# A change to a kernel

A Trainium2 kernel in raw Bass. Each change is traced through the code before it is run; then its result is given, and at the end why.

## The inputs

From the reference program:

~~~python
kernel_name = 'mk_adaln_attn_ffn_d1_seqx_r8_1b65b6'
~~~

The reference program's inputs, by name, type and shape:

~~~text
x: float32 [4, 256, 128]
cond_1024: float32 [4, 128]
L0_cond_w_q: float32 [128, 128]
L0_cond_b_q: float32 [128]
L0_cond_w_k: float32 [128, 128]
L0_cond_b_k: float32 [128]
L0_cond_w_v: float32 [128, 128]
L0_cond_b_v: float32 [128]
L0_cond_w_o: float32 [128, 128]
L0_cond_b_o: float32 [128]
L0_cond_w_f1: float32 [128, 512]
L0_cond_b_f1: float32 [512]
L0_cond_w_f2: float32 [512, 128]
L0_cond_b_f2: float32 [128]
L0_cond_w_ada: float32 [128, 768]
L0_cond_b_ada: float32 [768]
L0_attn_W_dq: float32 [128, 32]
L0_attn_W_uq: float32 [32, 128]
L0_attn_W_dkv: float32 [128, 32]
L0_attn_W_uk: float32 [32, 128]
L0_attn_W_uv: float32 [32, 128]
L0_attn_W_o: float32 [128, 128]
L0_cond2_Wx: float32 [128, 512]
L0_cond2_Wh: float32 [128, 512]
L0_cond2_b: float32 [512]
L0_ffn_w1: float32 [128, 512]
L0_ffn_b1: float32 [512]
L0_ffn_w2: float32 [512, 128]
L0_ffn_b2: float32 [128]
~~~

## The kernel

This version passes the check below. Parts that the changes do not touch are left out, as marked.

~~~python
import math
from contextlib import ExitStack
import concourse.bass as bass
from concourse import mybir
ALU = mybir.AluOpType
ACT = mybir.ActivationFunctionType
AX = mybir.AxisListType
F32 = mybir.dt.float32
F16 = mybir.dt.float16
BF16 = mybir.dt.bfloat16
B, S, D, H = 4, 256, 128, 16
HD = D // H
FF = 512
P = 128
HALVES = S // P
TILES = B * HALVES
GROUP = 4
NG = H // GROUP
FC = FF // P
VP = 32
LN_EXP = "natural_log_exp_and_others"
TANH_EXP = "exp_and_others"
EPS = 1e-7
MAX_TANH_ARG = 1.0 - 1e-5
CLIP = math.atanh(0.9999899864196777)
LN_EPS = 1e-6
TINY = EPS * EPS
SERIES_TO = 0.25
def _beta(a, b):
    return math.exp(math.lgamma(a) + math.lgamma(b) - math.lgamma(a + b))
HEADS_UP = _beta(HD / 2, 0.5) / _beta(D / 2, 0.5)
SCALE = 1.0 / math.sqrt(HD)
MASKED = -1e30
QK_SCALE = 1024.0
SLOTS = 4
(X_SQ, ARG, IS_SMALL, LN_MINUS, LN_PLUS, N_SQ, ALPHA, V_FACTOR, NORM_SQ, U_NORM,
 XY, TANH_N, Y_FACTOR, Y_SQ, X_WEIGHT, U_WEIGHT, DENOM, F1_FACTOR, ROOT, NEWTON, GUARDED) = range(21)
SMALL_COLS = 21
STEPS = 32
CHUNKS = S // STEPS
GW = 4 * B
H_SCALE = 4096.0
W_SCALE = 16.0
A_SCALE = H_SCALE * W_SCALE
BF16_PARTS = 3
BIAS_ROWS = BF16_PARTS * 4
def adaln_attention_lstm_ffn(nc, x, cond, w_q, b_q, w_k, b_k, w_v, b_v, w_o, b_o, w_f1, b_f1, w_f2, b_f2,
                             w_ada, b_ada, W_dq, W_uq, W_dkv, W_uk, W_uv, W_o, Wx, Wh, b_g, w1, b1, w2, b2, out):
    with ExitStack() as ctx:
        def sb(name, shape, dt=F32):
            return ctx.enter_context(nc.sbuf_tensor(name, shape, dt))
        def ps(name, shape, dt=F32):
            return ctx.enter_context(nc.psum_tensor(name, shape, dt))
        def sem(name):
            return ctx.enter_context(nc.semaphore(name))
        ident = sb("ident", [P, P])
# ... lines 57 to 78 left out
        wx = sb("wx", [P, 4, D])
        wh = sb("wh", [P, 4, D])
        bg = sb("bg", [1, 4, D])
        bg_rows = sb("bg_rows", [BIAS_ROWS, D], BF16)
        gate_cols = sb("gate_cols", [BIAS_ROWS, STEPS * GW], BF16)
        wox = sb("wox", [P, 4, D])
        wha = sb("wha", [P, 4, D], F16)
        whb = sb("whb", [P, 4, D], F16)
# ... lines 87 to 112 left out
        oTs = sb("oTs", [P, 2, S])
# ... lines 114 to 116 left out
        st6 = sb("st6", [P, TILES, 6])
        mv = sb("mv", [P, TILES, 2])
        nq = sb("nq", [P, 3, 3 * TILES])
        hn_x = tb[:].rearrange("p t n -> p (t n)")[:, 0:3 * TILES * H]
        hn_t = tb[:].rearrange("p t n -> p (t n)")[:, 512:512 + 3 * TILES * H]
        mx = sb("mx", [P, 2, GROUP])
        pt_mla = q_sq[:].rearrange("p a t h d -> p (a t h d)")[:, 1024:2048].rearrange("p (a n) -> p a n", a=2)
        q_tm_flat = q_tm[:].rearrange("p a t h d -> p (a t h d)")
        wdT = q_tm_flat[0:64, 0:P]
        woT = q_tm_flat[:, 0:P]
        bg_parts = p_mla[0:1].rearrange("p a n -> p (a n)").bitcast(BF16)[:, 0:BIAS_ROWS * D].rearrange("p (r n) -> p r n", n=D)
        gates = sb("gates", [P, 2, 5 * B])
        so = sb("so", [P, 2, B])
        pr = sb("pr", [P, 2, 2 * B])
        th = sb("th", [P, 2, B])
        ha = sb("ha", [P, 2, B], F16)
        hb = sb("hb", [P, 2, B], F16)
        h0 = sb("h0", [P, B])
        hist = v_tm[:].rearrange("p t n -> p (t n)").rearrange("p (t b) -> p t b", b=B)
        gel = ta[:].rearrange("p (a f) n -> p a f n", a=2)
        o_sb = tb[:, 0:2, :]
        xT = x1_tm[:].rearrange("p t n -> p (t n)")
        oT = qT[:].rearrange("p t n -> p (t n)")
        bank = ps("bank", [P, 8, 512])
        ld_x = sem("ld_x")
        ld_ada = sem("ld_ada")
        ld_qkv = sem("ld_qkv")
        ld_cff = sem("ld_cff")
        ld_mla = sem("ld_mla")
# ... lines 146 to 149 left out
        dve = sem("dve_chain")
# ... lines 151 to 217 left out
        mo_copied = sem("mo_copied")
        mo_turned = sem("mo_turned")
        mo_normed = sem("mo_normed")
# ... lines 221 to 223 left out
        bias_ready = sem("bias_ready")
        wo_turned = sem("wo_turned")
        woT_ready = sem("woT_ready")
        wox_mm = sem("wox_mm")
        wox_ready = sem("wox_ready")
        x_turned = sem("x_turned")
        xT_ready = sem("xT_ready")
        w_ready = sem("w_ready")
        h_ready = sem("h_ready")
        hb_ready = sem("hb_ready")
        hist_ready = sem("hist_ready")
        gates_mm = sem("gates_mm")
        gates_act = sem("gates_act")
        c_new = sem("c_new")
        th_act = sem("th_act")
        p_ready = sem("p_ready")
        ff_mm = sem("ff_mm")
        gel_ready = sem("gel_ready")
        y_mm = sem("y_mm")
        y_ready = sem("y_ready")
        stored = [sem("stored_even"), sem("stored_odd")]
        block = ctx.enter_context(nc.Block())
        qk_f = q_tm[:].rearrange("p a t h d -> p (a t h) d")
        def doubled(a):
            return a.unsqueeze(2).to_broadcast([P, TILES * H, 2, HD])
        x_tiles = x.rearrange("b (h p) d -> p (b h) d", p=P)
        x_steps = x.rearrange("b (c t) d -> b t c d", t=STEPS)
        out_steps = out.rearrange("b (c t) d -> c t b d", t=STEPS)
        def row(a):
            return a.rearrange("(a n) -> a n", a=1)
        def spread(a, n=P):
            return row(a).partition_broadcast(n).rearrange("p a n -> p (a n)")
        def column(a, c):
            return a.rearrange("(c p) -> p c", c=c)
        def flat(a):
            return a.rearrange("p t n -> p (t n)")
        UNITS = [(0, g, b, 0) for g in range(NG) for b in range(B)]
        UNITS += [(1, g, b, i) for g in range(NG) for b in range(B) for i in range(2)]
        GROUPS = [(half, g, b) for half in range(HALVES) for g in range(NG) for b in range(B)]
        FIRST_UNITS = B * NG
        SECOND_UNITS = 2 * B * NG
        ADA_PARTS = ((0, 2 * D), (2 * D, 6 * D))
        INPUTS_AT = {STEPS - 4: (0, 3), STEPS - 3: (3, 6), STEPS - 2: (6, 9)}
        free_steps = [t for t in range(S) if t % STEPS not in INPUTS_AT]
        slot_of = {t: divmod(i, 3) for i, t in enumerate(free_steps)}
        NO_SLOT = (S, 0)
        TAIL_FROM = free_steps[3 * (SECOND_UNITS + 3) + 2]
        FFN_FROM = S // 2
        FFN_EVERY = 16
        PIECES = [(c, 0, P) for c in range(CHUNKS - 1)] + [(CHUNKS - 1, 0, P - VP), (CHUNKS - 1, P - VP, P)]
        LAST = len(PIECES) - 1
        FFN_STEPS = [FFN_FROM + FFN_EVERY * c for c in range(CHUNKS - 1)] + [S - VP // B]
        ffn_of = {t0 + i: (p, i) for p, t0 in enumerate(FFN_STEPS) for i in range(min(FFN_EVERY, S - t0))}
        NO_PIECE = (LAST, S)
        def group_of(m):
            return m if m < FIRST_UNITS else FIRST_UNITS + (m - FIRST_UNITS) // 2
        def last_unit(g):
            return g if g < FIRST_UNITS else FIRST_UNITS + 2 * (g - FIRST_UNITS) + 1
        def blocks(m):
            half, g, b, i = UNITS[m]
            if half == 0:
                return [(GROUP * g + j, j, 0) for j in range(GROUP)]
            return [(GROUP * g + 2 * i + j, 2 * i + j, kc) for j in range(2) for kc in range(2)]
# ... lines 287 to 289 left out
        def _(sp):
# ... lines 291 to 316 left out
            for w_s, w_d in ((wx, Wx), (wh, Wh)):
                src = w_d.rearrange("k (g n) -> k g n", g=4)
                sp.dma_start(w_s[:, 0, :], src[:, 2, :]).then_inc(ld_rnn, 16)
                sp.dma_start(w_s[:, 1:3, :], src[:, 0:2, :]).then_inc(ld_rnn, 16)
                sp.dma_start(w_s[:, 3, :], src[:, 3, :]).then_inc(ld_rnn, 16)
            bsrc = row(b_g).rearrange("a (g n) -> a g n", g=4)
            sp.dma_start(bg[:, 0, :], bsrc[:, 2, :]).then_inc(ld_rnn, 16)
            sp.dma_start(bg[:, 1:3, :], bsrc[:, 0:2, :]).then_inc(ld_rnn, 16)
            sp.dma_start(bg[:, 3, :], bsrc[:, 3, :]).then_inc(ld_rnn, 16)
            sp.dma_start(w1s[:], w1).then_inc(ld_rnn, 16)
            sp.dma_start(b1s[:], column(b1, FC), allow_slow_non_contiguous=True).then_inc(ld_rnn, 16)
            sp.dma_start(w2s[:], w2.rearrange("(c p) d -> p c d", p=P)).then_inc(ld_rnn, 16)
            sp.dma_start(b2s[:], row(b2)).then_inc(ld_rnn, 16)
# ... lines 330 to 332 left out
            for g in range(NG):
                sp.wait_ge(qT_ready, g + 1)
                for j in range(GROUP):
                    rows = slice(SLOTS * HD * j, SLOTS * HD * (j + 1))
                    sp.dma_start(q_slab[rows, GROUP * g + j, :], qS[rows, g, :]).then_inc(slab_group[g], 16)
            sp.wait_ge(bias_part, 2 * BF16_PARTS - 1)
            sp.dma_start(bg_rows[:], bg_parts).then_inc(bias_ready, 16)
            sp.wait_ge(zeros, 3)
            sp.wait_ge(mq_ready, 2)
            for h in range(H):
                sp.dma_start(qz[h * HD:(h + 1) * HD, h, :], flat(qT[h * HD:(h + 1) * HD])).then_inc(qz_group[h // GROUP], 16)
            for p, (c, a, z) in enumerate(PIECES):
                sp.wait_ge(y_ready, p + 1)
# ... lines 346 to 349 left out
        def _(pool):
            nc.gpsimd.memset(ident[:], 0.0).then_inc(consts, 1)
            nc.gpsimd.memset(mask[:], 0.0).then_inc(consts, 1)
            nc.gpsimd.memset(gate_cols[:], 0.0).then_inc(consts, 1)
            nc.gpsimd.memset(ones[:], 1.0).then_inc(consts, 1)
            pool.wait_ge(consts, 4)
            nc.gpsimd.affine_select(out=ident[:], in_=ident[:], compare_op=ALU.not_equal, fill=1.0, base=0,
                                    pattern=[[-1, P]], channel_multiplier=1).then_inc(consts, 1)
            nc.gpsimd.affine_select(out=mask[:], in_=mask[:], compare_op=ALU.is_ge, fill=MASKED, base=0,
                                    pattern=[[0, GROUP], [-1, P]], channel_multiplier=1).then_inc(consts, 1)
            pool.wait_ge(consts, 5)
            nc.gpsimd.tensor_copy(identb[:], ident[:]).then_inc(consts, 1)
            nc.gpsimd.tensor_copy(identh[:], ident[:]).then_inc(consts, 1)
            nc.gpsimd.memset(vaug[:], 0.0).then_inc(vaug_zero, 1)
            pool.wait_ge(vaug_zero, 1)
            nc.gpsimd.memset(vaug[:, :, :, HD:HD + 1], HEADS_UP).then_inc(zeros, 1)
            nc.gpsimd.memset(q_slab, 0.0).then_inc(zeros, 1)
            for i in range(BF16_PARTS):
                nc.gpsimd.affine_select(out=gate_cols[:], in_=gate_cols[:], compare_op=ALU.not_equal, fill=1.0, base=-4 * i,
                                        pattern=[[0, STEPS], [-1, 4], [0, B]], channel_multiplier=1).then_inc(consts, 1)
                pool.wait_ge(consts, 9 + i)
            pool.wait_ge(score_mm, 2 * B * NG)
# ... lines 372 to 386 left out
        def _(act):
            act.dma_start(x_tm[:], x_tiles).then_inc(ld_x, 16)
            taken = [0, 0, 0]
            def col(k):
                return small[:, k, :]
            def root(a, y):
                taken[0] += 1
                act.wait_ge(roots_in, taken[0])
                nc.scalar.activation(y, a, ACT.Ln).then_inc(act_ch, 1)
                taken[1] += 1
                act.wait_ge(act_ch, taken[1])
                nc.scalar.activation(y, y, ACT.Exp, scale=-0.5).then_inc(roots_out, 1)
            def squared(src):
                for k in range(2):
                    taken[2] += 1
                    act.wait_ge(sq_in, taken[2])
                    ts = slice(TILES // 2 * k, TILES // 2 * (k + 1))
                    nc.scalar.activation(flat(tb[:, ts]), flat(src[:, ts]), ACT.Square).then_inc(sq_out, 1)
            def front_roots(k):
                root(col(ARG), col(ROOT))
                act.wait_ge(ratio_ready, k)
                nc.scalar.activation(col(LN_PLUS), col(ARG), ACT.Ln, bias=1.0)
                nc.scalar.activation(col(LN_MINUS), col(ARG), ACT.Ln, bias=1.0, scale=-1.0).then_inc(ln_ready, 1)
                root(col(ARG), col(ROOT))
            def join_roots(k):
                squared(ta)
                root(col(GUARDED), col(NORM_SQ))
                squared(ta)
                root(col(GUARDED), col(Y_FACTOR))
                nc.scalar.preload_act_table_set(TANH_EXP)
                act.wait_ge(tanh_in, k)
                nc.scalar.activation(col(TANH_N), col(U_NORM), ACT.Tanh).then_inc(tanh_out, 1)
            nc.scalar.preload_act_table_set(LN_EXP)
            front_roots(1)
# ... lines 421 to 435 left out
            for g in range(NG):
                act.wait_ge(q_turned, g + 1)
                nc.scalar.activation(qS[:, g, :], bank[:, NG + g, :].bitcast(F16), ACT.Copy).then_inc(qT_ready, 1)
            for w in range(2 * B * NG):
                act.wait_ge(score_mm, w + 1)
# ... lines 441 to 443 left out
                nc.scalar.activation(p_cond[w % 6], bank[:, 2 * pair:2 * pair + 2, :].rearrange("p k n -> p (k n)"),
                                     ACT.Exp, scale=SCALE / QK_SCALE ** 2).then_inc(exp_done, 1)
            for k in range(2):
                act.wait_ge(oT_mm, k + 1)
# ... lines 448 to 455 left out
            for w in (wx, bg):
                for g0, g1, f in ((0, 3, .5), (3, 4, 1.)):
                    nc.scalar.mul(w[:, g0:g1, :], w[:, g0:g1, :], A_SCALE * f).then_inc(w_ready, 1)
            for g0, g1, f in ((0, 3, .5), (3, 4, 1.)):
                nc.scalar.mul(wh[:, g0:g1, :], wh[:, g0:g1, :], W_SCALE * f).then_inc(w_ready, 1)
            act.wait_ge(w_ready, 6)
            nc.scalar.activation(wha[:].rearrange("p g n -> p (g n)"), wh[:].rearrange("p g n -> p (g n)"), ACT.Copy).then_inc(w_ready, 1)
            nc.scalar.mul(h0[:], condT[:], H_SCALE).then_inc(w_ready, 1)
            nc.scalar.preload_act_table_set(LN_EXP)
            front_roots(2)
# ... lines 466 to 477 left out
            act.wait_ge(wox_mm, 1)
            nc.scalar.activation(wox[:].rearrange("p g n -> p (g n)"), bank[:, 5, :], ACT.Copy).then_inc(wox_ready, 1)
            for k in range(2):
                act.wait_ge(co_turned, k + 1)
# ... lines 482 to 485 left out
            for k in range(2):
                act.wait_ge(x_turned, k + 1)
                nc.scalar.activation(xT[:, 512 * k:512 * k + 512], bank[:, k, :], ACT.Copy).then_inc(xT_ready, 1)
            def m_exp(m):
                act.wait_ge(mx_ready, m + 1)
                if m >= 2:
                    act.wait_ge(mt_mm, m - 1)
                n = P * (UNITS[m][0] + 1)
                for j in range(512 // n):
                    ins = nc.scalar.activation(p_mla[:, m % 2, j * n:(j + 1) * n], bank[:, m % 2, j * n:(j + 1) * n],
                                               ACT.Exp, bias=mx[:, m % 2, j:j + 1])
                ins.then_inc(mp_ready, 1)
            for m in range(FIRST_UNITS):
                m_exp(m)
            def gelu(p):
                c, a, z = PIECES[p]
                act.wait_ge(ff_mm, p + 1)
                if 2 <= p < LAST:
                    act.wait_ge(y_mm, p - 1)
                for f in range(FC):
                    nc.scalar.activation(gel[:, c % 2, f, a:z], bank[:, c % 2, f * P + a:f * P + z], ACT.Gelu,
                                         scale=1.0 / H_SCALE, bias=b1s[:, f:f + 1]).then_inc(gel_ready, 1)
            def act_jobs(t):
                m, w = slot_of.get(t, NO_SLOT)
                if w == 0 and 1 <= m <= SECOND_UNITS:
                    yield lambda: m_exp(FIRST_UNITS + m - 1)
                p, i = ffn_of.get(t, NO_PIECE)
                if i == 2:
                    yield lambda: gelu(p)
            for t in range(S):
                k = t % 2
                src = bank[:, 6 + (t // STEPS) % 2, (t % STEPS) * GW:(t % STEPS + 1) * GW]
                if t == 0:
                    act.wait_ge(c_new, 1)
                act.wait_ge(gates_mm, t + 1)
                nc.scalar.activation(gates[:, k, 0:GW], src, ACT.Tanh, scale=1.0 / A_SCALE).then_inc(gates_act, 1)
                act.wait_ge(c_new, t + 2)
                nc.scalar.activation(th[:, k, :], gates[:, 1 - k, 4 * B:5 * B], ACT.Tanh, scale=0.5).then_inc(th_act, 1)
                for job in act_jobs(t):
                    job()
            gelu(LAST)
        @block.vector
        def _(vec):
            counts = {}
            def go(ins, signal=None):
                s = dve if signal is None else signal
                ins.then_inc(s, 1)
                counts[id(s)] = counts.get(id(s), 0) + 1
                return s
            def done(s=dve):
                vec.wait_ge(s, counts[id(s)])
            def step(ins, signal=None):
                done(go(ins, signal))
            V = nc.vector
            def wide(a):
                return a.unsqueeze(2).to_broadcast([P, TILES, D])
            def statistics(src):
                for t in range(TILES):
                    go(V.bn_stats(st6[:, t, :], src[:, t, :]))
                done()
                for t in range(TILES):
                    go(V.bn_aggr(mv[:, t, :], st6[:, t, :]))
                done()
# ... lines 549 to 555 left out
            for k, (a, z) in enumerate(ADA_PARTS):
                vec.wait_ge(ada_mm, k + 1)
                V.tensor_tensor(ada4[:, a:z], bank[0:B, 1 + k, 0:z - a], ada_b[:, a:z], ALU.add).then_inc(ada_rows, 1)
            def col(k):
                return small[:, k, :]
            def rsqrt(a, y, t, asked_since=0):
                vec.wait_ge(roots_out, counts[id(roots_in)] - asked_since)
                step(V.tensor_tensor(t, y, y, ALU.mult))
                step(V.scalar_tensor_tensor(t, t, -0.5, a, ALU.mult, ALU.mult))
                step(V.scalar_tensor_tensor(y, t, 1.5, y, ALU.add, ALU.mult))
            def half(a, k):
                n = a.shape[1] // 2
                return a[:, n * k:n * (k + 1)]
            def norms(dst):
                for k in range(2):
                    vec.wait_ge(sq_out, counts[id(sq_in)] - 1 + k)
                    go(V.tensor_reduce(half(dst, k), half(tb, k), AX.X, ALU.add))
                done()
            def front(src, part):
                first = part == 0
                mean, var = mv[:, :, 0], mv[:, :, 1]
                def scaled(tiles):
                    for t in tiles:
                        go(V.scalar_tensor_tensor(ta[:, t, :], src[:, t, :], mv[:, t, 0:1], ada[:, t // HALVES, part + 1, :], ALU.subtract, ALU.mult))
# ... lines 580 to 612 left out
                step(V.tensor_scalar(col(V_FACTOR), col(V_FACTOR), CLIP, 1.0, ALU.mult, ALU.min))
            def join(src, part, dst, signal):
                norms(col(NORM_SQ))
                step(V.tensor_scalar(col(GUARDED), col(NORM_SQ), TINY, None, ALU.max), roots_in)
# ... lines 617 to 652 left out
            def head_sums(t):
                vec.wait_ge(squares, t + 1)
                go(V.tensor_reduce(hn[:, :, t, :], q_sq[:, :, t], AX.X, ALU.add))
            for t in range(TILES):
                vec.wait_ge(qkv_mm, t + 1)
                V.scalar_tensor_tensor(q_tm[:, :, t].rearrange("p a h d -> p a (h d)"),
                                       bank[:, 2 + t % 4, 0:3 * D].rearrange("p (a n) -> p a n", a=3), small[:, V_FACTOR, t:t + 1],
                                       bqkv[:], ALU.mult, ALU.add).then_inc(qkv_ready, 1)
                if t:
                    head_sums(t - 1)
# ... lines 663 to 682 left out
            vec.wait_ge(q_high, 1)
            V.tensor_tensor(q_pair[:, :, 2:SLOTS, :], doubled(q_f[:, 0:n, :]), q_pair[:, :, 0:2, :], ALU.subtract).then_inc(q_low, 1)
            vec.wait_ge(k_high, 1)
            V.tensor_tensor(k_pair[:, :, 1:SLOTS:2, :], doubled(q_f[:, n:2 * n, :]), k_pair[:, :, 0:SLOTS:2, :], ALU.subtract).then_inc(k_low, 1)
            for g in range(NG):
                vec.wait_ge(k_turned, g + 1)
                V.tensor_copy(kS[:, g, :], bank[:, g, :].bitcast(F16)).then_inc(kT_ready, 1)
            def o_copy(u):
                vec.wait_ge(pv_mm, u + 1)
                if u >= 2:
                    vec.wait_ge(o_turned, u - 1)
                V.tensor_copy(oTs[:, u % 2, :], bank[:, 4 + u % 2, 0:S]).then_inc(o_copied, 1)
            def o_norm(u):
                vec.wait_ge(o_turned, u + 1)
                g, bb = divmod(u, B)
                tr = bank[:, 6 + u % 2, 0:S].rearrange("p (h j v) -> p h j v", h=HALVES, j=GROUP)
                step(V.reciprocal(rd[:, u % 2], tr[:, :, :, HD]))
                o4 = o_tm[:].rearrange("p t (g j d) -> p t g j d", g=NG, d=HD)
                V.tensor_tensor(o4[:, HALVES * bb:HALVES * bb + HALVES, g], tr[:, :, :, 0:HD],
                                rd[:, u % 2].unsqueeze(3).to_broadcast([P, HALVES, GROUP, HD]), ALU.mult).then_inc(o_normed, 1)
            for u in range(B * NG):
                o_copy(u)
# ... lines 705 to 718 left out
            def f1_copy(t):
                vec.wait_ge(f1_turned, t + 1)
                if t >= 2:
                    vec.wait_ge(f2_tile, t - 1)
                V.tensor_copy(f1T[t % 2], bank[:, 4 + t % 2, :]).then_inc(f1T_ready, 1)
            for t in range(TILES):
                vec.wait_ge(f1_mm, t + 1)
                if t >= 2:
                    vec.wait_ge(f1_norm, t - 1)
                    vec.wait_ge(f1_turned, t - 1)
                V.tensor_tensor(f1_tm[t % 2], bank[:, 2 + t % 2, :], bf1_all[:], ALU.add).then_inc(f1_biased, 1)
                if t:
                    f1_copy(t - 1)
# ... lines 732 to 747 left out
            def m_max(m):
                half = UNITS[m][0]
                n = P * (half + 1)
                vec.wait_ge(ms_mm, m + 1)
                if m >= 2:
                    vec.wait_ge(mp_ready, m - 1)
                V.tensor_reduce(mx[:, m % 2, 0:512 // n], bank[:, m % 2, :].rearrange("p (j n) -> p j n", n=n), AX.X, ALU.max,
                                negate=True).then_inc(mx_ready, 1)
            def m_weights(m):
                vec.wait_ge(mt_mm, m + 1)
                if m >= 2:
                    vec.wait_ge(mpv_mm, m - 1)
                V.tensor_copy(pt_mla[:, m % 2, :], bank[:, 2 + m % 2, :]).then_inc(mt_ready, 1)
            def m_out(g):
                vec.wait_ge(mpv_mm, last_unit(g) + 1)
                if g >= 2:
                    vec.wait_ge(mo_turned, g - 1)
                V.tensor_copy(oTs[:, g % 2, 0:P], bank[:, 4, 0:P]).then_inc(mo_copied, 1)
            def m_norm(g):
                half, hg, b = GROUPS[g]
                vec.wait_ge(mo_turned, g + 1)
                tr = bank[:, 5, 0:P].rearrange("p (j v) -> p j v", j=GROUP)
                step(V.reciprocal(rdm[:, g % 2], tr[:, :, HD]))
                o4 = o_tm[:].rearrange("p t (g j d) -> p t g j d", g=NG, d=HD)
                V.tensor_tensor(o4[:, HALVES * b + half, hg], tr[:, :, 0:HD],
                                rdm[:, g % 2].unsqueeze(2).to_broadcast([P, GROUP, HD]), ALU.mult).then_inc(mo_normed, 1)
            def m_oT(half):
                vec.wait_ge(moT_mm, half + 1)
                for a, z in ((0, STEPS), (STEPS, P)):
                    V.tensor_copy(oT[:, half * 512 + a * B:half * 512 + z * B].rearrange("p (t b) -> p t b", b=B),
                                  bank[:, 0, :].rearrange("p (b t) -> p t b", b=B)[:, a:z, :]).then_inc(moT_ready, 1)
            m_max(0)
            for m in range(FIRST_UNITS):
                if m + 1 < FIRST_UNITS:
                    m_max(m + 1)
                m_weights(m)
                if m >= 1:
                    m_out(m - 1)
                if m >= 2:
                    m_norm(m - 2)
            m_out(FIRST_UNITS - 1)
            m_norm(FIRST_UNITS - 2)
            m_norm(FIRST_UNITS - 1)
            step(V.memset(gates[:], 0.0), c_new)
            m_oT(0)
            def result(p):
                c, a, z = PIECES[p]
                vec.wait_ge(y_mm, p + 1)
                vec.wait_ge(ld_xtb, 64)
                if 2 <= p < LAST:
                    vec.wait_ge(stored[c % 2], 16 * (c // 2))
                V.tensor_tensor(o_sb[a:z, c % 2, :], bank[a:z, 2 + c % 2, 0:D], x_tb[a:z, c, :], ALU.add).then_inc(y_ready, 1)
            def vec_jobs(t):
                m, w = slot_of.get(t, NO_SLOT)
                if w == 2 and m < SECOND_UNITS:
                    yield lambda: m_max(FIRST_UNITS + m)
                if w == 0 and 2 <= m <= SECOND_UNITS + 1:
                    yield lambda: m_weights(FIRST_UNITS + m - 2)
                if w == 1 and m >= 4 and m % 2 == 0 and m <= SECOND_UNITS + 2:
                    yield lambda: m_out(FIRST_UNITS + (m - 4) // 2)
                if w == 1 and m >= 5 and m % 2 == 1 and m <= SECOND_UNITS + 3:
                    yield lambda: m_norm(FIRST_UNITS + (m - 5) // 2)
                if t == TAIL_FROM + 1:
                    yield lambda: m_oT(1)
                p, i = ffn_of.get(t, NO_PIECE)
                if i == 7:
                    yield lambda: result(p)
            for t in range(S):
                k = t % 2
                vec.wait_ge(gates_act, t + 1)
                V.scalar_tensor_tensor(pr[:, k, :], gates[:, k, B:3 * B], 1.0, gates[:, k, 3 * B:5 * B], ALU.add, ALU.mult).then_inc(p_ready, 1)
                V.tensor_scalar(so[:, k, :], gates[:, k, 0:B], 1.0, 0.5 * H_SCALE, ALU.add, ALU.mult)
                vec.wait_ge(p_ready, t + 1)
                V.scalar_tensor_tensor(gates[:, 1 - k, 4 * B:5 * B], pr[:, k, B:2 * B], 0.5, pr[:, k, 0:B], ALU.mult, ALU.add).then_inc(c_new, 1)
                vec.wait_ge(th_act, t + 1)
                V.tensor_tensor(ha[:, k, :], so[:, k, :], th[:, k, :], ALU.mult).then_inc(h_ready, 1)
                hs = hist[:, t, :]
                V.tensor_tensor(hs, so[:, k, :], th[:, k, :], ALU.mult).then_inc(hist_ready, 1)
                vec.wait_ge(hist_ready, t + 1)
                V.tensor_tensor(hb[:, k, :], hs, ha[:, k, :], ALU.subtract).then_inc(hb_ready, 1)
                for job in vec_jobs(t):
                    job()
            result(LAST)
        @block.tensor
        def _(pe):
            T = nc.tensor
            pe.wait_ge(consts, 5)
            pe.wait_ge(ld_ada, 48)
            T.transpose(bank[:, 0, 0:B], cond4[:], ident[0:B, 0:B]).then_inc(cond_t, 1)
            pe.wait_ge(cond_ready, 1)
            for k, (a, z) in enumerate(ADA_PARTS):
                T.matmul(bank[0:B, 1 + k, 0:z - a], condT[:], ada_w[:, a:z], start=True, stop=True).then_inc(ada_mm, 1)
            def turn8(src, base, signal, ready=None, count=0):
                for k in range(2):
                    if ready is not None:
                        pe.wait_ge(ready, count + k + 1)
                    for t in range(4):
                        ins = T.transpose(bank[:, base + k, t * P:(t + 1) * P], src(4 * k + t), ident[:])
                    ins.then_inc(signal, 1)
# ... lines 847 to 849 left out
            for t in range(TILES):
                pe.wait_ge(vT_ready, 1 + t // 4)
                if t >= 4:
                    pe.wait_ge(qkv_ready, t - 3)
                T.matmul(bank[:, 2 + t % 4, 0:3 * D], vT[:, t, :], wqkv[:].rearrange("p a n -> p (a n)"), start=True, stop=True).then_inc(qkv_mm, 1)
            pe.wait_ge(consts, 8)
            for pair, low, base, signal in ((q_pair, q_low, NG, q_turned), (k_pair, k_low, 0, k_turned)):
                pe.wait_ge(low, 1)
                stacks = pair.rearrange("p (t g j) s d -> p t g (j s d)", t=TILES, g=NG)
                for g in range(NG):
# ... lines 860 to 862 left out
            def scores(w):
# ... lines 864 to 867 left out
                if w % (2 * B) == 0:
                    pe.wait_ge(slab_group[g], 16 * GROUP)
                if w == 1:
                    pe.wait_ge(kT_ready, NG)
# ... lines 872 to 876 left out
            def values(u, kc):
                g, bb = divmod(u, B)
                if kc == 0:
                    pe.wait_ge(exp_done, 2 * u + 2)
                    if u >= 2:
                        pe.wait_ge(o_copied, u - 1)
                for j in range(GROUP):
                    ins = T.matmul(bank[VP * j:VP * j + VP, 4 + u % 2, 0:S], vaug[:, HALVES * bb + kc, GROUP * g + j, :],
                                   p_cond[(2 * u + j // 2) % 6][:, (2 * kc + j % 2) * S:(2 * kc + j % 2 + 1) * S],
                                   start=(kc == 0), stop=(kc == 1), tile_position=(0, VP * j))
                if kc == 1:
                    ins.then_inc(pv_mm, 1)
            def o_turn(u):
                pe.wait_ge(o_copied, u + 1)
                if u >= 2:
                    pe.wait_ge(o_normed, u - 1)
                for half in range(HALVES):
                    ins = T.transpose(bank[:, 6 + u % 2, half * P:(half + 1) * P], oTs[:, u % 2, half * P:(half + 1) * P], ident[:])
                ins.then_inc(o_turned, 1)
            pe.wait_ge(kT_ready, 2)
            pe.wait_ge(vaug_ready, 1)
            N = 2 * B * NG
# ... lines 899 to 907 left out
            def o_project(k):
                pe.wait_ge(oT_ready, k + 1)
                for t in range(4 * k, 4 * k + 4):
                    ins = T.matmul(bank[:, 2 + k, (t % 4) * P:(t % 4 + 1) * P], vT[:, t, :], wo_c[:], start=True, stop=True)
                ins.then_inc(attn_mm, 1)
            def oT_half(k):
                pe.wait_ge(o_normed, B * NG - (B // 2) * (1 - k))
                for t in range(4):
                    ins = T.transpose(bank[:, 4 * (1 - k), t * P:(t + 1) * P], o_tm[:, 4 * k + t, :], ident[:])
                ins.then_inc(oT_mm, 1)
# ... lines 918 to 924 left out
            pe.wait_ge(ld_mla, 16 * 6)
            T.transpose(bank[0:64, 4, 0:P], wd[:].rearrange("p a n -> p (a n)"), ident[:]).then_inc(wd_turned, 1)
            pe.wait_ge(wdT_ready, 1)
            for i, (rows, w) in enumerate(((slice(0, 32), wu[0:32, 0, :]), (slice(32, 64), wu[32:64, 0, :]), (slice(32, 64), wu[32:64, 1, :]))):
# ... lines 929 to 932 left out
            def f1_product(t):
                if t >= 2:
                    pe.wait_ge(f1_biased, t - 1)
                T.matmul(bank[:, 2 + t % 2, :], vT[:, t, :], wf1[:], start=True, stop=True).then_inc(f1_mm, 1)
            def f1_turn(t):
                pe.wait_ge(f1_biased, t + 1)
                if t >= 2:
                    pe.wait_ge(f1T_ready, t - 1)
                for f in range(FC):
                    ins = T.transpose(bank[:, 4 + t % 2, f * P:(f + 1) * P], f1_tm[t % 2][:, f * P:(f + 1) * P], ident[:])
                ins.then_inc(f1_turned, 1)
            def f2_product(t):
                pe.wait_ge(f1T_ready, t + 1)
                for f in range(FC):
                    ins = T.matmul(bank[:, 6 + t // 4, (t % 4) * P:(t % 4 + 1) * P], f1T[t % 2][:, f * P:(f + 1) * P],
                                   wf2[:, f, :], start=(f == 0), stop=(f == FC - 1))
                ins.then_inc(f2_tile, 1)
# ... lines 950 to 957 left out
            pe.wait_ge(f1_norm, TILES)
            T.transpose(bank[:, 4, 0:P], wo_m[:], ident[:]).then_inc(wo_turned, 1)
            pe.wait_ge(woT_ready, 1)
            T.matmul(bank[:, 5, :], woT, wx[:].rearrange("p g n -> p (g n)"), start=True, stop=True).then_inc(wox_mm, 1)
            turn8(lambda t: v_tm[:, t, :], 0, co_turned, cond_out)
            pe.wait_ge(w_mla_ready, 2)
            for j, signal in ((0, mq_mm), (1, mk_mm)):
                for k in range(2):
                    pe.wait_ge(co_ready, k + 1)
                    T.matmul(bank[:, 2 + 2 * j + k, :], w_mla[:, j, :], flat(vT[:, 4 * k:4 * k + 4, :]), start=True, stop=True).then_inc(signal, 1)
            for k in range(2):
                for t in range(4):
# ... lines 970 to 992 left out
            def m_turn(m, blocks=range(4)):
                if blocks[0] == 0:
                    pe.wait_ge(mp_ready, m + 1)
                    if m >= 2:
                        pe.wait_ge(mt_ready, m - 1)
                for i in blocks:
                    ins = T.transpose(bank[:, 2 + m % 2, i * P:(i + 1) * P], p_mla[:, m % 2, i * P:(i + 1) * P], ident[:])
                if blocks[-1] == 3:
                    ins.then_inc(mt_mm, 1)
            def m_values(m, parts=range(4)):
                half, _, b, _ = UNITS[m]
                g = group_of(m)
                if parts[0] == 0:
                    pe.wait_ge(mt_ready, m + 1)
                    if g >= 1:
                        pe.wait_ge(mo_copied, g)
                for i in parts:
                    h, j, kc = blocks(m)[i]
                    ins = T.matmul(bank[VP * j:VP * j + VP, 4, 0:P], vaug[:, HALVES * b + kc, h, :], pt_mla[:, m % 2, i * P:(i + 1) * P],
                                   start=(kc == 0), stop=(kc == half), tile_position=(0, VP * j))
                if parts[-1] == 3:
                    ins.then_inc(mpv_mm, 1)
            def m_back(g):
                pe.wait_ge(mo_copied, g + 1)
                if g >= 1:
                    pe.wait_ge(mo_normed, g)
                T.transpose(bank[:, 5, 0:P], oTs[:, g % 2, 0:P], ident[:]).then_inc(mo_turned, 1)
            def m_turn_out(half):
                pe.wait_ge(mo_normed, (half + 1) * FIRST_UNITS)
                for b in range(B):
                    ins = T.transpose(bank[:, 0, b * P:(b + 1) * P], o_tm[:, HALVES * b + half, :], ident[:])
                ins.then_inc(moT_mm, 1)
            def inputs_of(c, parts):
                acc = bank[:, 6 + c % 2, :]
                by_gate = acc.rearrange("p (t g b) -> p t g b", g=4, b=B)
                cols = slice(c * P, (c + 1) * P)
                for i in parts:
                    if i == 0:
                        T.matmul(acc, bg_rows[:], gate_cols[:], start=True, stop=True, skip_group_check=True)
                    elif i <= 4:
                        T.matmul(by_gate[:, :, i - 1, :], wx[:, i - 1, :], xT[:, cols], start=False, stop=True, skip_group_check=True)
                    else:
                        if i == 5 and c in (0, 1, 4):
                            pe.wait_ge(moT_ready, (1, 2, None, None, 4)[c])
                        T.matmul(by_gate[:, :, i - 5, :], wox[:, i - 5, :], oT[:, cols], start=False, stop=True, skip_group_check=True)
            pe.wait_ge(ld_xtb, 64)
            for k in range(2):
                pe.wait_ge(co_ready, k + 1)
                for t in range(4):
                    ins = T.transpose(bank[:, k, t * P:(t + 1) * P], x_tb[:, 4 * k + t, :], ident[:])
                ins.then_inc(x_turned, 1)
            pe.wait_ge(mv_ready, 1)
            pe.wait_ge(bias_ready, 16)
            pe.wait_ge(consts, 11)
            pe.wait_ge(xT_ready, 2)
            inputs_of(0, range(0, 5))
            pe.wait_ge(mk_ready, 2)
            pe.wait_ge(qz_group[0], 16 * GROUP)
            pe.wait_ge(zeros, 4)
            m_scores(0)
            for m in range(FIRST_UNITS):
                if m + 1 < FIRST_UNITS:
                    if (m + 1) % B == 0:
                        pe.wait_ge(qz_group[(m + 1) // B], 16 * GROUP)
                    m_scores(m + 1)
                if m >= 1:
                    m_values(m - 1)
                m_turn(m)
                if m >= 2:
                    m_back(m - 2)
            m_values(FIRST_UNITS - 1)
            m_back(FIRST_UNITS - 2)
            m_back(FIRST_UNITS - 1)
            m_turn_out(0)
            pe.wait_ge(wox_ready, 1)
            inputs_of(0, range(5, 9))
            pe.wait_ge(w_ready, 9)
            def ffn_up(p, fs=range(FC)):
                c, a, z = PIECES[p]
                if fs[0] == 0:
                    pe.wait_ge(hist_ready, STEPS * c + z // B)
                    if p >= 2:
                        pe.wait_ge(gel_ready, FC * (p if p == LAST else p - 1))
                for f in fs:
                    ins = T.matmul(bank[:, c % 2, f * P + a:f * P + z], w1s[:, f * P:(f + 1) * P],
                                   hist[:, c * STEPS + a // B:c * STEPS + z // B, :].rearrange("p t b -> p (t b)"), start=True, stop=True)
                if fs[-1] == FC - 1:
                    ins.then_inc(ff_mm, 1)
            def ffn_down(p, parts):
                c, a, z = PIECES[p]
                y = bank[a:z, 2 + c % 2, 0:D]
                at = dict(tile_position=(0, a)) if z - a <= VP else {}
                for i in parts:
                    if i == 0:
                        if 2 <= p < LAST:
                            pe.wait_ge(y_ready, p - 1)
                        T.matmul(y, ones[:, a:z], b2s[:], start=True, stop=False, **at)
                        T.matmul(y, oT[:, c * P + a:c * P + z], wo_m[:], start=False, stop=False, **at)
                    else:
                        pe.wait_ge(gel_ready, FC * p + i)
                        ins = T.matmul(y, gel[:, c % 2, i - 1, a:z], w2s[:, i - 1, :], start=False, stop=(i == FC), **at)
                if parts[-1] == FC:
                    ins.then_inc(y_mm, 1)
            def pe_jobs(t):
                m, w = slot_of.get(t, NO_SLOT)
                if w == 0 and 3 <= m <= SECOND_UNITS + 2:
                    yield lambda: m_values(FIRST_UNITS + m - 3, range(3, 4))
                if w == 0 and m < SECOND_UNITS:
                    yield lambda: m_scores(FIRST_UNITS + m, 0)
                if w == 0 and m >= 5 and m % 2 == 1 and m <= SECOND_UNITS + 3:
                    yield lambda: m_back(FIRST_UNITS + (m - 5) // 2)
                if w == 1 and m < SECOND_UNITS:
                    yield lambda: m_scores(FIRST_UNITS + m, 1)
                if w == 1 and 1 <= m <= SECOND_UNITS:
                    yield lambda: m_turn(FIRST_UNITS + m - 1, range(0, 1))
                if w == 2 and 1 <= m <= SECOND_UNITS:
                    yield lambda: m_turn(FIRST_UNITS + m - 1, range(1, 4))
                if w == 2 and 2 <= m <= SECOND_UNITS + 1:
                    yield lambda: m_values(FIRST_UNITS + m - 2, range(0, 3))
                if t == TAIL_FROM:
                    yield lambda: m_turn_out(1)
                if t % STEPS in INPUTS_AT and t < S - STEPS:
                    yield lambda: inputs_of(t // STEPS + 1, range(*INPUTS_AT[t % STEPS]))
                p, i = ffn_of.get(t, NO_PIECE)
                if i in (0, 1):
                    yield lambda: ffn_up(p, range(2 * i, 2 * i + 2))
                if i in (2, 3, 4):
                    yield lambda: ffn_down(p, (range(0, 1), range(1, 3), range(3, 5))[i - 2])
            for t in range(S):
                k = (t + 1) % 2
                acc = bank[:, 6 + (t // STEPS) % 2, (t % STEPS) * GW:(t % STEPS + 1) * GW]
                if t:
                    pe.wait_ge(h_ready, t)
                def add(w, h):
                    for g in range(4):
                        ins = T.matmul(acc[:, g * B:(g + 1) * B], w[:, g, :], h, start=False, stop=True, skip_group_check=True)
                    return ins
                if t == 0:
                    add(wh, h0[:]).then_inc(gates_mm, 1)
                else:
                    add(wha, ha[:, k, :])
                    add(whb, ha[:, k, :])
                    pe.wait_ge(hb_ready, t)
                    add(wha, hb[:, k, :]).then_inc(gates_mm, 1)
                for job in pe_jobs(t):
                    job()
            ffn_down(LAST, range(0, 1))
            ffn_up(LAST)
            ffn_down(LAST, range(1, FC + 1))
_INS = ['x', 'cond_1024', 'L0_cond_w_q', 'L0_cond_b_q', 'L0_cond_w_k', 'L0_cond_b_k', 'L0_cond_w_v', 'L0_cond_b_v',
        'L0_cond_w_o', 'L0_cond_b_o', 'L0_cond_w_f1', 'L0_cond_b_f1', 'L0_cond_w_f2', 'L0_cond_b_f2', 'L0_cond_w_ada',
        'L0_cond_b_ada', 'L0_attn_W_dq', 'L0_attn_W_uq', 'L0_attn_W_dkv', 'L0_attn_W_uk', 'L0_attn_W_uv', 'L0_attn_W_o',
        'L0_cond2_Wx', 'L0_cond2_Wh', 'L0_cond2_b', 'L0_ffn_w1', 'L0_ffn_b1', 'L0_ffn_w2', 'L0_ffn_b2']
def kernel(**inputs):
    import numpy as np
    import concourse.bacc as bacc
# ... lines 1149 to 1151 left out
    for name in _INS:
        a = np.ascontiguousarray(inputs[name])
        arrays[f"in_{name}"] = a
        args.append(nc.dram_tensor(f"in_{name}", a.shape, mybir.dt.from_np(a.dtype), kind="ExternalInput").ap())
    args.append(nc.dram_tensor("out_y", (B, S, D), F32, kind="ExternalOutput").ap())
# ... lines 1157 to 1160 left out
~~~

## The check

Each version is built for the chip and then run in the instruction-level simulator with its race detector on. The run must end, and the outputs must be finite and agree with the reference within bounds. A version can fail by a data race, a semaphore race, a deadlock, NaN or inf, wrong values, a read of memory that it has not written, or a refusal by the build. The simulator fills memory that was never written with NaN and refuses most reads of bytes that still belong to an earlier tile.

## Change 1, to the kernel above

~~~diff
--- before.py
+++ after.py
@@ -126,11 +126,10 @@
         woT = q_tm_flat[:, 0:P]
         bg_parts = p_mla[0:1].rearrange("p a n -> p (a n)").bitcast(BF16)[:, 0:BIAS_ROWS * D].rearrange("p (r n) -> p r n", n=D)
         gates = sb("gates", [P, 2, 5 * B])
-        so = sb("so", [P, 2, B])
         pr = sb("pr", [P, 2, 2 * B])
-        th = sb("th", [P, 2, B])
-        ha = sb("ha", [P, 2, B], F16)
-        hb = sb("hb", [P, 2, B], F16)
+        h_fac = sb("h_fac", [P, 2, B, 3])
+        h_off = sb("h_off", [P, 2, B, 3], F16)
+        h_low = sb("h_low", [P, 2, B, 3], F16)
         h0 = sb("h0", [P, B])
         hist = v_tm[:].rearrange("p t n -> p (t n)").rearrange("p (t b) -> p t b", b=B)
         gel = ta[:].rearrange("p (a f) n -> p a f n", a=2)
@@ -233,8 +232,11 @@
         hb_ready = sem("hb_ready")
         hist_ready = sem("hist_ready")
         gates_mm = sem("gates_mm")
+        out_mm = sem("out_mm")
         gates_act = sem("gates_act")
+        out_act = sem("out_act")
         c_new = sem("c_new")
+        so_ready = sem("so_ready")
         th_act = sem("th_act")
         p_ready = sem("p_ready")
         ff_mm = sem("ff_mm")
@@ -257,6 +259,13 @@
             return a.rearrange("(c p) -> p c", c=c)
         def flat(a):
             return a.rearrange("p t n -> p (t n)")
+        def inner_bank(c):
+            return bank[:, 6 + c % 2, 0:STEPS * 3 * B].rearrange("p (t g b) -> p t g b", g=3, b=B)
+        def out_bank(c):
+            at = (c % 4) * STEPS * B
+            return bank[:, 5 - c // 4, at:at + STEPS * B].rearrange("p (t b) -> p t b", b=B)
+        def back_bank(g):
+            return bank[:, 5, 0:P] if g < FIRST_UNITS else bank[:, 4, P:2 * P]
         UNITS = [(0, g, b, 0) for g in range(NG) for b in range(B)]
         UNITS += [(1, g, b, i) for g in range(NG) for b in range(B) for i in range(2)]
         GROUPS = [(half, g, b) for half in range(HALVES) for g in range(NG) for b in range(B)]
@@ -514,13 +523,15 @@
                     yield lambda: gelu(p)
             for t in range(S):
                 k = t % 2
-                src = bank[:, 6 + (t // STEPS) % 2, (t % STEPS) * GW:(t % STEPS + 1) * GW]
+                inner = inner_bank(t // STEPS)[:, t % STEPS].rearrange("p g b -> p (g b)")
                 if t == 0:
                     act.wait_ge(c_new, 1)
                 act.wait_ge(gates_mm, t + 1)
-                nc.scalar.activation(gates[:, k, 0:GW], src, ACT.Tanh, scale=1.0 / A_SCALE).then_inc(gates_act, 1)
+                nc.scalar.activation(gates[:, k, B:GW], inner, ACT.Tanh, scale=1.0 / A_SCALE).then_inc(gates_act, 1)
+                act.wait_ge(out_mm, t + 1)
+                nc.scalar.activation(gates[:, k, 0:B], out_bank(t // STEPS)[:, t % STEPS], ACT.Tanh, scale=1.0 / A_SCALE).then_inc(out_act, 1)
                 act.wait_ge(c_new, t + 2)
-                nc.scalar.activation(th[:, k, :], gates[:, 1 - k, 4 * B:5 * B], ACT.Tanh, scale=0.5).then_inc(th_act, 1)
+                nc.scalar.activation(h_fac[:, k, :, 1], gates[:, 1 - k, 4 * B:5 * B], ACT.Tanh, scale=0.5).then_inc(th_act, 1)
                 for job in act_jobs(t):
                     job()
             gelu(LAST)
@@ -766,7 +777,7 @@
             def m_norm(g):
                 half, hg, b = GROUPS[g]
                 vec.wait_ge(mo_turned, g + 1)
-                tr = bank[:, 5, 0:P].rearrange("p (j v) -> p j v", j=GROUP)
+                tr = back_bank(g).rearrange("p (j v) -> p j v", j=GROUP)
                 step(V.reciprocal(rdm[:, g % 2], tr[:, :, HD]))
                 o4 = o_tm[:].rearrange("p t (g j d) -> p t g j d", g=NG, d=HD)
                 V.tensor_tensor(o4[:, HALVES * b + half, hg], tr[:, :, 0:HD],
@@ -788,7 +799,11 @@
             m_out(FIRST_UNITS - 1)
             m_norm(FIRST_UNITS - 2)
             m_norm(FIRST_UNITS - 1)
+            go(V.memset(h_fac[:], 0.0))
+            go(V.memset(h_off[:], 0.0))
             step(V.memset(gates[:], 0.0), c_new)
+            done()
+            step(V.memset(h_off[:, :, :, 0], -1.0))
             m_oT(0)
             def result(p):
                 c, a, z = PIECES[p]
@@ -816,15 +831,17 @@
                 k = t % 2
                 vec.wait_ge(gates_act, t + 1)
                 V.scalar_tensor_tensor(pr[:, k, :], gates[:, k, B:3 * B], 1.0, gates[:, k, 3 * B:5 * B], ALU.add, ALU.mult).then_inc(p_ready, 1)
-                V.tensor_scalar(so[:, k, :], gates[:, k, 0:B], 1.0, 0.5 * H_SCALE, ALU.add, ALU.mult)
                 vec.wait_ge(p_ready, t + 1)
                 V.scalar_tensor_tensor(gates[:, 1 - k, 4 * B:5 * B], pr[:, k, B:2 * B], 0.5, pr[:, k, 0:B], ALU.mult, ALU.add).then_inc(c_new, 1)
+                vec.wait_ge(out_act, t + 1)
+                V.tensor_scalar(h_fac[:, k, :, 2], gates[:, k, 0:B], 1.0, 0.5 * H_SCALE, ALU.add, ALU.mult).then_inc(so_ready, 1)
+                vec.wait_ge(so_ready, t + 1)
                 vec.wait_ge(th_act, t + 1)
-                V.tensor_tensor(ha[:, k, :], so[:, k, :], th[:, k, :], ALU.mult).then_inc(h_ready, 1)
-                hs = hist[:, t, :]
-                V.tensor_tensor(hs, so[:, k, :], th[:, k, :], ALU.mult).then_inc(hist_ready, 1)
-                vec.wait_ge(hist_ready, t + 1)
-                V.tensor_tensor(hb[:, k, :], hs, ha[:, k, :], ALU.subtract).then_inc(hb_ready, 1)
+                V.tensor_tensor(h_off[:, k, :, 2], h_fac[:, k, :, 2], h_fac[:, k, :, 1], ALU.mult).then_inc(h_ready, 1)
+                vec.wait_ge(h_ready, t + 1)
+                V.tensor_tensor_scan(h_low[:, k].rearrange("p b s -> p (b s)"), h_fac[:, k].rearrange("p b s -> p (b s)"),
+                                     h_off[:, k].rearrange("p b s -> p (b s)"), 0.0, ALU.mult, ALU.subtract).then_inc(hb_ready, 1)
+                V.tensor_tensor(hist[:, t, :], h_fac[:, k, :, 2], h_fac[:, k, :, 1], ALU.mult).then_inc(hist_ready, 1)
                 for job in vec_jobs(t):
                     job()
             result(LAST)
@@ -1006,6 +1023,8 @@
                     pe.wait_ge(mt_ready, m + 1)
                     if g >= 1:
                         pe.wait_ge(mo_copied, g)
+                    if g >= FIRST_UNITS + 2:
+                        pe.wait_ge(mo_normed, g - 1)
                 for i in parts:
                     h, j, kc = blocks(m)[i]
                     ins = T.matmul(bank[VP * j:VP * j + VP, 4, 0:P], vaug[:, HALVES * b + kc, h, :], pt_mla[:, m % 2, i * P:(i + 1) * P],
@@ -1016,25 +1035,27 @@
                 pe.wait_ge(mo_copied, g + 1)
                 if g >= 1:
                     pe.wait_ge(mo_normed, g)
-                T.transpose(bank[:, 5, 0:P], oTs[:, g % 2, 0:P], ident[:]).then_inc(mo_turned, 1)
+                T.transpose(back_bank(g), oTs[:, g % 2, 0:P], ident[:]).then_inc(mo_turned, 1)
             def m_turn_out(half):
                 pe.wait_ge(mo_normed, (half + 1) * FIRST_UNITS)
                 for b in range(B):
                     ins = T.transpose(bank[:, 0, b * P:(b + 1) * P], o_tm[:, HALVES * b + half, :], ident[:])
                 ins.then_inc(moT_mm, 1)
             def inputs_of(c, parts):
-                acc = bank[:, 6 + c % 2, :]
-                by_gate = acc.rearrange("p (t g b) -> p t g b", g=4, b=B)
+                def of_gate(g):
+                    return out_bank(c) if g == 0 else inner_bank(c)[:, :, g - 1, :]
+                hot = gate_cols[:].rearrange("r (t g b) -> r t g b", g=4, b=B)
                 cols = slice(c * P, (c + 1) * P)
                 for i in parts:
                     if i == 0:
-                        T.matmul(acc, bg_rows[:], gate_cols[:], start=True, stop=True, skip_group_check=True)
+                        T.matmul(inner_bank(c), bg_rows[:], hot[:, :, 1:4, :], start=True, stop=True, skip_group_check=True)
+                        T.matmul(out_bank(c), bg_rows[:], hot[:, :, 0, :], start=(c % 4 == 0), stop=True, skip_group_check=True)
                     elif i <= 4:
-                        T.matmul(by_gate[:, :, i - 1, :], wx[:, i - 1, :], xT[:, cols], start=False, stop=True, skip_group_check=True)
+                        T.matmul(of_gate(i - 1), wx[:, i - 1, :], xT[:, cols], start=False, stop=True, skip_group_check=True)
                     else:
                         if i == 5 and c in (0, 1, 4):
                             pe.wait_ge(moT_ready, (1, 2, None, None, 4)[c])
-                        T.matmul(by_gate[:, :, i - 5, :], wox[:, i - 5, :], oT[:, cols], start=False, stop=True, skip_group_check=True)
+                        T.matmul(of_gate(i - 5), wox[:, i - 5, :], oT[:, cols], start=False, stop=True, skip_group_check=True)
             pe.wait_ge(ld_xtb, 64)
             for k in range(2):
                 pe.wait_ge(co_ready, k + 1)
@@ -1045,7 +1066,6 @@
             pe.wait_ge(bias_ready, 16)
             pe.wait_ge(consts, 11)
             pe.wait_ge(xT_ready, 2)
-            inputs_of(0, range(0, 5))
             pe.wait_ge(mk_ready, 2)
             pe.wait_ge(qz_group[0], 16 * GROUP)
             pe.wait_ge(zeros, 4)
@@ -1065,7 +1085,7 @@
             m_back(FIRST_UNITS - 1)
             m_turn_out(0)
             pe.wait_ge(wox_ready, 1)
-            inputs_of(0, range(5, 9))
+            inputs_of(0, range(0, 9))
             pe.wait_ge(w_ready, 9)
             def ffn_up(p, fs=range(FC)):
                 c, a, z = PIECES[p]
@@ -1112,6 +1132,7 @@
                 if t == TAIL_FROM:
                     yield lambda: m_turn_out(1)
                 if t % STEPS in INPUTS_AT and t < S - STEPS:
+                    yield lambda: pe.wait_ge(out_act, t + 1)
                     yield lambda: inputs_of(t // STEPS + 1, range(*INPUTS_AT[t % STEPS]))
                 p, i = ffn_of.get(t, NO_PIECE)
                 if i in (0, 1):
@@ -1120,20 +1141,26 @@
                     yield lambda: ffn_down(p, (range(0, 1), range(1, 3), range(3, 5))[i - 2])
             for t in range(S):
                 k = (t + 1) % 2
-                acc = bank[:, 6 + (t // STEPS) % 2, (t % STEPS) * GW:(t % STEPS + 1) * GW]
+                in_acc, out_acc = inner_bank(t // STEPS)[:, t % STEPS], out_bank(t // STEPS)[:, t % STEPS]
                 if t:
                     pe.wait_ge(h_ready, t)
-                def add(w, h):
-                    for g in range(4):
-                        ins = T.matmul(acc[:, g * B:(g + 1) * B], w[:, g, :], h, start=False, stop=True, skip_group_check=True)
+                def add(w, h, gs):
+                    for g in gs:
+                        ins = T.matmul(out_acc if g == 0 else in_acc[:, g - 1], w[:, g, :], h, start=False, stop=True, skip_group_check=True)
                     return ins
+                inner, out_gate = range(1, 4), range(0, 1)
                 if t == 0:
-                    add(wh, h0[:]).then_inc(gates_mm, 1)
+                    add(wh, h0[:], inner).then_inc(gates_mm, 1)
+                    add(wh, h0[:], out_gate).then_inc(out_mm, 1)
                 else:
-                    add(wha, ha[:, k, :])
-                    add(whb, ha[:, k, :])
+                    high, low = h_off[:, k, :, 2], h_low[:, k, :, 2]
+                    add(wha, high, inner)
+                    add(whb, high, inner)
+                    add(wha, high, out_gate)
+                    add(whb, high, out_gate)
                     pe.wait_ge(hb_ready, t)
-                    add(wha, hb[:, k, :]).then_inc(gates_mm, 1)
+                    add(wha, low, inner).then_inc(gates_mm, 1)
+                    add(wha, low, out_gate).then_inc(out_mm, 1)
                 for job in pe_jobs(t):
                     job()
             ffn_down(LAST, range(0, 1))
~~~

### Trace

1. The hunks in order.
- Buffers: `so`, `th`, `ha`, `hb` give way to `h_fac` (fp32), `h_off` and `h_low` (fp16), each [P, 2, B, 3].
- New semaphores: `out_mm`, `out_act`, `so_ready`.
- Helpers: `inner_bank(c)` is bank 6 + c%2, columns 0:384. `out_bank(c)` is bank 5 − c//4, 128 columns from (c%4)·128. `back_bank(g)` is bank 5 [0:128] for g < 16, else bank 4 [128:256].
- ScalarE loop: the gate Tanh splits into an inner read and an output-gate read; tanh(c) goes to `h_fac[..., 1]`.
- `m_norm` reads `back_bank(g)`.
- VectorE memsets of `h_fac` and `h_off`, then −1 into slot 0 of `h_off`.
- VectorE loop: `h_fac[..., 2]`, `h_off[..., 2]`, a scan into `h_low`, then `hist`.
- `m_values` gains a wait on `mo_normed`; `m_back` writes `back_bank(g)`.
- `inputs_of` splits over the two banks; `inputs_of(0, ...)` runs whole after `m_turn_out(0)`.
- `pe_jobs` waits on `out_act` before `inputs_of`; the PE loop splits the gates.

2. Constants. FIRST_UNITS = 16, SECOND_UNITS = 32. Each chunk has 29 free steps. TAIL_FROM = free_steps[107]; 107 = 3·29 + 20, so t = 116. The inputs of chunk 4 are issued at t = 124..126. So bank 5 is the output gate for chunks 0..3, and bank 4 from t = 124.

3. The scan values. With state = a·state − b, per batch entry: slot 0 gives 0·state − (−1) = 1, slot 1 gives th·1 − 0 = th, slot 2 gives so·th − high, the residue that `hb` held. Slot 0 of `h_fac` and slot 1 of `h_off` keep their memset zeros. This rests on the state staying fp32; the page "VectorE: DVE Perf Modes" of the Trainium skill lists fp32 internal compute. All operands are SBUF starting at partition 0, with contiguous (b s).

4. The memsets. `done()` waits for both `go` memsets before `h_off[:, :, :, 0]` is overwritten, and `step` waits for that one. ScalarE first writes `h_fac` after `act.wait_ge(c_new, 2)`, an increment by a VectorE instruction issued after `done()`. Ordered.

5. VectorE and ScalarE handoffs in the loop.
- The high product waits on `so_ready` and `th_act`; the scan waits on `h_ready`. The `hist` product reads factors covered by the same waits.
- ScalarE rewrites `h_fac[:, k, :, 1]` at t+2 after `c_new` ≥ t+4, which VectorE raises behind the scan and `hist` of step t; VectorE's queue is strict FIFO.
- PE reads of `h_off` and `h_low` slot k for step t+1 end with `out_mm` = t+2. ScalarE waits for that before `out_act` = t+2, and VectorE waits `out_act` ≥ t+3 before rewriting at t+2.
- `gates[:, k, 0:B]` is rewritten at t+2 after `out_mm` t+3, which follows `h_ready` t+2 and thus `so_ready`. No stale read arises.

6. Do the banks collide within a step? The page "PSUM — Partial Sum Buffer" of the Trainium skill says two engines on one bank and quadrant collide even at disjoint columns, and that matmuls complete in program order. After `gates_mm`, PE writes only `out_acc` (bank 5 or 4) while ScalarE reads bank 6 or 7. Step t+1 writes wait for `h_ready` ≥ t+1, which follows `so_ready`, `out_act` and `gates_act`. `inputs_of` writes the output bank only after `pe.wait_ge(out_act, t + 1)`, and ScalarE's next read waits on a later `out_mm`. The other inner bank was last read a chunk earlier.

7. Bank 5 at the start. `inputs_of(0, ...)` overwrites bank 5 [0:128], read by `m_norm(15)`. `m_turn_out(0)` waits `mo_normed` ≥ 16 first, and `wox_ready` covers ScalarE's read of the bank. The removed call carried no wait; the `moT_ready` wait at i == 5 remains. Whether the `wx` scaling is awaited earlier lies in lines left out; the call only moved later.

8. Written bits, bank 5. At c = 0 `start=True` clears the whole bank and sets [0:128]. For c = 1, 2, 3 the bias matmul has start False, finds clear bits at 128, 256 and 384, and overwrites without clearing the running chunk. No other write reaches bank 5 in the loop: `m_back` for g ≥ 16 uses bank 4, scores use banks 0 and 1, turns 2 and 3.

9. Written bits, bank 4 during attention. Does `m_back`'s transpose into [128:256] land inside an open `m_values` group in [0:128]? Unit U's blocks 0..2 run at slot (U+2, w 2), block 3 at (U+3, w 0). Blocks 2 and 3 are one head: kc 0 starts, kc 1 accumulates. `m_back` runs at w 0 after block 3 in yield order. Example: slot m = 5, w 0 closes unit 2, then `m_back(16)`; unit 3 starts at w 2 with fresh `start=True` on its own quadrants. No group is open across the transpose. Unit 2's finished data survives, since only bits are cleared.

10. Bank 4 collisions. Group G' (second phase) has units 2G' and 2G'+1. PE writes `m_values` from (2G'+2, w 2) to (2G'+4, w 0). VectorE runs `m_out(G')` at (2G'+4, w 1). PE runs `m_back(G')` at (2G'+5, w 0) and VectorE `m_norm(G')` at (2G'+5, w 1).
- `m_out(G')` against unit 2G'+2 at (2G'+4, w 2): `pe.wait_ge(mo_copied, g)` closes it.
- At (2G'+5, w 0) PE writes block 3 and the transpose; `m_norm` waits for `mo_turned`, after both.
- At (2G'+5, w 2) unit 2G'+3 has g = 17+G'. Is `m_norm(16+G')` finished? It raises `mo_normed` to 17+G'; the new wait asks only g − 1 = 16+G', and for G' = 0 it is skipped (17 < 18).

11. Testing that gap by the step chain. `m_norm` is a VectorE job after step t (w 1). The PE job follows the matmuls of a later step t', which wait `h_ready` ≥ t'. With t' = t+1 that is raised in VectorE step t, before the job. `hb_ready` ≥ t' likewise comes from step t. First case: m = 5, w 1 is index 16, t = 16; w 2 is t = 17. PE step 17 waits `h_ready` and `hb_ready` ≥ 17, both from VectorE step 16, ahead of `m_norm(16)`. The PE jobs at t = 17 are `m_turn(20, 1..3)`, which has no wait as blocks[0] ≠ 0, then `m_values(19, 0..2)`. That waits `mt_ready` ≥ 20, which needs `m_weights(19)`, run by VectorE at (m = 5, w 0), t = 15, and `mo_copied` ≥ 17, from t = 13. Neither follows `m_norm(16)`. So PE writes bank 4 [0:128], heads j = 2, 3 (partitions 64..127), while VectorE may read bank 4 [128:256] on all partitions. The bytes are disjoint but bank and quadrants are shared, with nothing ordering them. In the passing code that read was in bank 5.

12. Does the new wait cover later groups? For unit 21, g = 18, it needs `mo_normed` ≥ 17, meaning `m_norm(16)`, but the concurrent read is `m_norm(17)`. It is one short for odd units throughout.

13. Remaining places. `out_bank(4)` at t = 124 follows `m_turn_out(1)`, which waits `mo_normed` ≥ 32, so bank 4 is free and `start=True` resets its bits. Every new wait names an increment made earlier in the step chain, so no cycle forms.

14. Weighing. Values, initialisation and deadlock close. The unordered pair at t = 16/17, PE write against VectorE read in bank 4, is the first fault and recurs every second slot. The forecast is a PSUM bank conflict reported as a data race; the doubt is whether the detector tracks banks rather than bytes.

Verdict before the run: it fails with a data race (chance of passing: 22 in 100).

### Result

The version failed with a data race.

~~~text
PsumBankConflict: PSUM bank conflict (core 0): PE WRITE(bank) and the earlier DVE READ(bank) both use PSUM bank 4, partitions 64-95, and nothing orders them: the earlier instruction is DVE instruction #563 and engine PE is only synchronized with DVE instructions through #561.
Prior Instruction I-3401 : DVE Reciprocal wait:S[mo_turned]>=17 out=[dt.float32@rdm_set:[[8, 128], [1, 4]]] in=[dt.float32@bank_set+2184:[[4096, 128], [32, 4]]]  update:S[dve_chain]++1
Current Instruction I-7871 :  PE Matmult wait:S[mo_copied]>=17 out=[dt.float32@bank_set+264192:[[4096, 32], [1, 128]]] in=[dt.float32@q_sq_set+1536:[[3072, 128], [1, 128]], dt.float32@vaug_set+1088:[[4096, 128], [1, 32]]] start_tensor_calc=True stop_tensor_calc=False tile_size=(128, 32) tile_position=(0, 64) 
  Fil
~~~

## Trying a fix

Steps 11 and 12 found it: PE I-7871 is unit 19's head at partitions 64-95, DVE I-3401 is `m_norm(16)`'s reciprocal in bank 4. Odd units must wait for `mo_normed` ≥ g, from 17 on; even units must keep g - 1, because their group's `m_back` comes later.

~~~diff
--- before.py
+++ after.py
@@ -1024,6 +1024,6 @@
                     if g >= 1:
                         pe.wait_ge(mo_copied, g)
-                    if g >= FIRST_UNITS + 2:
-                        pe.wait_ge(mo_normed, g - 1)
+                    if g > FIRST_UNITS:
+                        pe.wait_ge(mo_normed, g - 1 + UNITS[m][3])
                 for i in parts:
                     h, j, kc = blocks(m)[i]
~~~

Unit 19 now waits for `mo_normed` ≥ 17, which `m_norm(16)` raises after both its reads, and every later odd unit waits likewise. The new risk is a deadlock, but `m_back` stands two slots' thirds earlier in PE order and VectorE's `m_norm` job needs nothing from the waiting PE job. Even units ask for a count already reached. Remaining doubt is a hidden fault after t = 17, chiefly the switch to bank 4 at t = 124, whose order traced clean. Chance of passing: 88 in 100.

The patched version passed the check.

The run confirms that unit 19 and the later odd units are now ordered behind `m_norm`, and that no deadlock or later fault shows; the patched version was not run on a chip. The patch cures the fault and gives up only the overlap of the read with that write. "even units must keep g - 1" holds only as an upper limit. A wait for g there would stand in PE order before `m_back(g - 1)`, which `m_norm(g - 1)` needs, and would deadlock. It is that `m_back`, of the group before theirs, that sets the limit. The wait for g - 1 itself is not needed: earlier PE waits already cover that count.

## Why change 1 failed

The rule comes from the message and agrees with the Trainium skill, "PSUM — Partial Sum Buffer": two engines on one bank and quadrant collide even at disjoint columns. In the passing kernel `m_norm` read bank 5, which `m_values` does not write, so no such wait was needed. On a chip an overlap would, by that page, raise `PSUM_COLLISION` and corrupt reads (not run).

The trace in hindsight. Step 11 decided it, and step 12 found the wait one short for odd units, which the term `UNITS[m][3]` of the patched version supplies.

Step 6 says that after `gates_mm` "PE writes only `out_acc`": the step's jobs also write banks 0 to 4, and `inputs_of` writes the other inner bank.

The message settles step 14's doubt: for two engines in PSUM the detector tracks bank and partitions, not bytes. Step 7 left the `wx` scaling wait to left-out lines, but printed lines settle it: ScalarE passes `act.wait_ge(w_ready, 6)` before the copies that raise `xT_ready`, and PE waits for `xT_ready` ≥ 2 before `inputs_of(0, ...)`. Step 8's score banks rest on the omitted `m_scores`, though the printed `m_max` and `m_exp` read banks m % 2.

To carry over. When a PSUM region is moved into a bank that another engine also uses in an interleaved schedule, list every read and write of that bank and quadrant by slot, and evaluate the guarding wait's value for the first, odd and even units; disjoint columns give no protection.
